# A change to a kernel

A Trainium2 kernel in raw Bass. Each change is traced through the code before it is run; then its result is given, and at the end why.

## The inputs

The reference program's inputs, by name, type and shape:

~~~text
L0_attn_a_x: float32 [4, 1024, 256]
L0_attn_a_W_q: float32 [256, 256]
L0_attn_a_W_k: float32 [256, 256]
L0_attn_a_W_v: float32 [256, 256]
L0_attn_a_W_o: float32 [256, 256]
L0_attn_a_W_down_kv: float32 [256, 64]
L0_attn_a_W_up_k: float32 [64, 256]
L0_attn_a_W_up_v: float32 [64, 256]
L0_attn_b_Wq: float32 [256, 256]
L0_attn_b_Wv: float32 [256, 256]
L0_attn_b_Wg: float32 [256, 256]
L0_attn_b_Wo: float32 [256, 256]
L0_attn_b_beta: float32 [16]
L0_attn_b_ln_gamma: float32 [256]
L0_attn_b_ln_beta: float32 [256]
L0_ffn_gate_w: float32 [256, 8]
L0_ffn_w1: float32 [8, 256, 1024]
L0_ffn_w2: float32 [8, 1024, 256]
L1_attn_a_qkv_w: float32 [768, 256]
L1_attn_a_out_w: float32 [256, 256]
L1_attn_b_Wi: float32 [256, 256]
L1_attn_b_Wf: float32 [256, 256]
L1_attn_b_Wg: float32 [256, 256]
L1_attn_b_conv_i: float32 [256, 4]
L1_attn_b_conv_f: float32 [256, 4]
L1_attn_b_g_norm_weight: float32 [256]
L1_attn_b_Wo: float32 [256, 256]
L1_ffn_U1: float32 [256, 64]
L1_ffn_V1: float32 [64, 1024]
L1_ffn_b1: float32 [1024]
L1_ffn_U2: float32 [1024, 64]
L1_ffn_V2: float32 [64, 256]
L1_ffn_b2: float32 [256]
~~~

## The kernel

This version passes the check below. Parts that the changes do not touch are left out, as marked.

~~~python
import math
import numpy as np
from contextlib import ExitStack
import concourse.bass as bass
from concourse import mybir
F32 = mybir.dt.float32
F32R = mybir.dt.float32r
BF16 = mybir.dt.bfloat16
U32 = mybir.dt.uint32
ALU = mybir.AluOpType
ACT = mybir.ActivationFunctionType
AXX = mybir.AxisListType.X
ds = bass.ds
P = 128
B, T, D = 4, 1024, 256
NT = B * T // P
TB = T // P
DC = D // P
G = 4
# ... lines 20 to 23 left out
START = 4
# ... lines 25 to 33 left out
    def sem(self, name):
        s = self.nc.alloc_semaphore(f"{self.name}_{name}")
        self.sems.append(s)
        self.all_sems.append(s)
        return s
# ... lines 39 to 54 left out
    def __init__(self, ph, X, ident, hT, ps_t, buffers=1):
        self.nc, self.X, self.ident, self.hT, self.ps_t, self.buffers = ph.nc, X, ident, hT, ps_t, buffers
# ... lines 57 to 111 left out
def skewed_turns(eng, turn):
    with eng.Fori(0, B - 1) as b:
        for h in range(2):
            turn(b * 2 + h, h, True, True)
    turn(NG - 2, 0, True, False)
    turn(NG - 1, 1, False, False)
# ... lines 118 to 133 left out
        self.tiles = self.u1, self.v1, v1_top, v1_rest, self.bias1, self.u2, self.v2, self.bias2
# ... lines 135 to 149 left out
        self.tiles = [ph.sb(n, [P, DC, D]) for n in ("wi", "wf", "wg", "wo")]
# ... lines 151 to 158 left out
def low_rank_ffn(nc, ph, X, ident, W, out=None, following=None):
# ... lines 160 to 180 left out
    with nc.Block() as block:
# ... lines 182 to 281 left out
        def _(pe):
# ... lines 283 to 296 left out
            def hidden(g, m):
# ... lines 298 to 303 left out
                for j in range(2):
                    half = slice(j * R, (j + 1) * R)
# ... lines 306 to 355 left out
def retention(nc, ph, X, ident, a, acc, raw):
# ... lines 357 to 362 left out
    S = ph.sb("S", [P, DC, GT])
# ... lines 364 to 374 left out
    sums = Rounded(ph, X, acc, raw)
# ... lines 376 to 389 left out
    with nc.Block() as block:
# ... lines 391 to 397 left out
        def _(pool):
# ... lines 399 to 402 left out
            def turn(g, more):
# ... lines 404 to 409 left out
            with pool.Fori(0, NG - 2) as g:
                turn(g, True)
            for g in (NG - 2, NG - 1):
                turn(g, False)
        @block.vector
        def _(dve):
# ... lines 416 to 435 left out
            def turn(g, h, following, more):
# ... lines 437 to 465 left out
            skewed_turns(dve, turn)
        @block.scalar
        def _(act):
# ... lines 469 to 484 left out
            def turn(g, h, following, more):
# ... lines 486 to 496 left out
            skewed_turns(act, turn)
        @block.tensor
        def _(pe):
# ... lines 500 to 521 left out
            def turn(g, h, following, more):
# ... lines 523 to 561 left out
            skewed_turns(pe, turn)
def gated_recurrence(nc, ph, X, ident, W):
# ... lines 564 to 592 left out
    with nc.Block() as block:
# ... lines 594 to 597 left out
        def _(pool):
# ... lines 599 to 602 left out
            def turn(g, more):
# ... lines 604 to 609 left out
            with pool.Fori(0, NG - 2) as g:
                turn(g, True)
            for g in (NG - 2, NG - 1):
                turn(g, False)
        @block.vector
        def _(dve):
# ... lines 616 to 633 left out
            def turn(g, h, following, more):
# ... lines 635 to 661 left out
            skewed_turns(dve, turn)
        @block.scalar
        def _(act):
# ... lines 665 to 694 left out
            def turn(g, h, following, more):
# ... lines 696 to 713 left out
            skewed_turns(act, turn)
        @block.tensor
        def _(pe):
# ... lines 717 to 733 left out
            def turn(g, h, following, more):
# ... lines 735 to 759 left out
            skewed_turns(pe, turn)
def expert_ffn(nc, ph, X, ident, a, raw, then):
    E, FF = a["L0_ffn_w1"].shape[0], a["L0_ffn_w1"].shape[2]
# ... lines 763 to 796 left out
def route(nc, ph, X, ident, a, E, R, C, KT, h_rows, acc, idxT, gT, raw):
# ... lines 798 to 804 left out
    sc, ex, pr = (ph.sb(n, [P, TB, B, E]) for n in ("sc", "ex", "pr"))
    mx, sm, rc = (ph.sb(n, [P, TB, B]) for n in ("mx", "sm", "rc"))
    PR = [ph.sb(f"PR{i}", [2 * R, TH]) for i in range(2)]
    vals, idx = ph.sb("vals", [2 * R, KT]), ph.sb("idx", [2 * R, KT], U32)
    rowf = ph.sb("rowf", [2 * R, KT])
    both = ph.sb("both", [P, 2, C, 2 * R])
# ... lines 811 to 813 left out
    ps_x = ph.ps("ps_x", [P, TB, B, E])
# ... lines 815 to 822 left out
    x_tr, x_ok, e_ok, p_ok = ph.sem("x_tr"), ph.sem("x_ok"), ph.sem("e_ok"), ph.sem("p_ok")
# ... lines 824 to 826 left out
    with nc.Block() as block:
# ... lines 828 to 855 left out
        def _(dve):
# ... lines 857 to 870 left out
            wide = lambda m: m[:, :, :].rearrange("p j b -> p (j b)").unsqueeze(2).to_broadcast([P, TB * B, E])
            flat = lambda m: m[:, :, :, :].rearrange("p j b e -> p (j b) e")
            dve.wait_ge(x_tr, START + 1)
            nc.vector.tensor_copy(flat(sc), flat(ps_x))
# ... lines 875 to 878 left out
            dve.wait_ge(e_ok, START + 1)
# ... lines 880 to 886 left out
            for r in range(KT // 8):
                now, after, eight = PR[r % 2], PR[(r + 1) % 2], slice(8 * r, 8 * r + 8)
# ... lines 889 to 892 left out
                if r < KT // 8 - 1:
                    nc.vector.match_replace(after[:, :], vals[:, eight], now[:, :], -1.0).then_inc(struck, 1)
# ... lines 895 to 913 left out
        def _(act):
# ... lines 915 to 923 left out
            nc.scalar.activation(ex[:, :, :, :], sc[:, :, :, :], ACT.Exp).then_inc(e_ok, 1)
# ... lines 925 to 927 left out
        def _(pe):
            pe.wait_ge(weights, 48)
            def score(g):
                pe.wait_ge(ln.hTok, START + (g + 1) * DC)
                pe.wait_ge(s_sb, START + g)
                for c in range(DC):
                    i = nc.tensor.matmul(ps_s[0:E, :], gate_w[:, c, :], hT[:, c, ds(g * GT, GT)],
                                         start=(c == 0), stop=(c == DC - 1))
                i.then_inc(s_mm, 1)
            ln.tensor(pe, 0)
            with pe.Fori(0, NG // 2 - 1) as p:
                for s in range(2):
                    ln.tensor(pe, p * 2 + s + 1, 1 - s)
                    score(p * 2 + s)
            ln.tensor(pe, NG - 1, 1)
            score(NG - 2)
            score(NG - 1)
            pe.wait_ge(s_sb, START + NG)
            for b in range(B):
                for j in range(TB):
                    i = nc.tensor.transpose(ps_x[:, j % G * 2 + j // G, b, :], scT[:, (b * TB + j) * P:(b * TB + j + 1) * P],
# ... lines 949 to 966 left out
def experts(nc, ph, ident, E, C, M, h_rows, acc, idxT, gT, raw, then):
# ... lines 968 to 990 left out
    def quarter(s, k):
        if k < 2:
            return [t[:, k, :] for t in (raw.w1, *w1p[s])]
        half = slice((k - 2) * M // 2, (k - 1) * M // 2)
        return [t[:, half, :] for t in (raw.w2, *w2p[s])]
    def expert_turns(eng, turn):
        for s in range(2):
            turn(s, s, s == 0, False)
        with eng.Fori(1, EP - 1) as ep:
            for s in range(2):
                turn(ep * 2 + s, s, False, False)
        for s in range(2):
            turn(E - 2 + s, s, False, s == 1)
    cells = lambda t, e: t[:, :, :].rearrange("p c (b e) -> p b c e", e=E)[:, :, :, ds(e, 1)]
    with nc.Block() as block:
# ... lines 1006 to 1073 left out
        def _(dve):
# ... lines 1075 to 1098 left out
            def turn(e, s, first, last):
# ... lines 1100 to 1110 left out
            expert_turns(dve, turn)
        @block.scalar
        def _(act):
# ... lines 1114 to 1129 left out
            def turn(e, s, first, last):
# ... lines 1131 to 1140 left out
            expert_turns(act, turn)
        @block.tensor
        def _(pe):
# ... lines 1144 to 1151 left out
            def turn(e, s, first, last):
# ... lines 1153 to 1183 left out
            expert_turns(pe, turn)
# ... lines 1185 to 1199 left out
        self.A = ph.sb("sums", [P, NT - 2 * G, D])
# ... lines 1201 to 1250 left out
def attention_decay(nc, ph, X, ident, a):
# ... lines 1252 to 1254 left out
    with ExitStack() as own:
        V = ph.sb("V", [P, B, H, TB, HD + 1])
# ... lines 1257 to 1261 left out
def attention_window(nc, name, X, ident, a, raw, held, late):
    qparts = nc.dram_tensor(f"{name}_qparts", (B * D, PARTS, T), BF16, kind="Internal").ap()
    kparts = nc.dram_tensor(f"{name}_kparts", (B * D, PARTS, TB * KBLK + NGL), BF16, kind="Internal").ap()
    OD = nc.dram_tensor(f"{name}_OD", (2, 2, B * H // 2, HD, GT), F32, kind="Internal").ap()
    OS = nc.dram_tensor(f"{name}_OS", (B * H // 2, 4, GT), F32, kind="Internal").ap()
    with ExitStack() as own:
        V = Phase(nc, own, name).sb("V", [P, B, H, TB, HD + 1])
# ... lines 1269 to 1280 left out
class SplitSets:
# ... lines 1282 to 1312 left out
    def sync(self, sp, g):
        s, b, h = g % 2, g // 2, g % 2
        def cols(k):
            return slice(P if k == 3 and h == 0 else 0, GT - P if k == 1 and h == 1 else GT)
# ... lines 1317 to 1329 left out
def project_latent(nc, ph, X, ident, a, parts, V):
# ... lines 1331 to 1349 left out
    consts, wl_mm, table_ok = ph.sem("consts"), ph.sem("wl_mm"), ph.sem("table_ok")
# ... lines 1351 to 1358 left out
    with nc.Block() as block:
# ... lines 1360 to 1388 left out
        def _(dve):
# ... lines 1390 to 1398 left out
            dve.wait_ge(table_ok, START + 2)
# ... lines 1400 to 1415 left out
        def _(act):
            ln.scalar(act, 0, 0)
            act.wait_ge(tabled, 32)
            for n, table in enumerate((falls, grows)):
                nc.scalar.mul(table[:, :], table[:, :], D ** 0.25 * math.exp(0.01 * (T // 2 - n))).then_inc(table_ok, 1)
# ... lines 1421 to 1479 left out
class SplitBlocks:
# ... lines 1481 to 1531 left out
    def sync(self, sp, g):
        s, b, h = g % 2, g // 2, g % 2
        def out(t, n, lo, tile, w):
            rows = t[b * D:(b + 1) * D, n, lo:lo + w].rearrange("(h c i) t -> c h i t", c=DC, i=HD // 2)
# ... lines 1536 to 1546 left out
def project_rotary(nc, ph, X, ident, raw, qparts, kparts, V):
# ... lines 1548 to 1562 left out
    with nc.Block() as block:
# ... lines 1564 to 1585 left out
        def _(dve):
# ... lines 1587 to 1590 left out
            def products(g, s):
                h, u = g % 2, 2 * g + s
                now = slice(h * GT, (h + 1) * GT)
# ... lines 1594 to 1611 left out
                total(g, 0)
                products(g, 1)
                if g < NG - 2:
                    ln.vector_rows(dve, g + 2)
                total(g, 1)
            split.vector(dve, NG - 1)
        @block.scalar
        def _(act):
            act.wait_ge(raw.next_in, loaded)
            for odd in range(2):
                nc.scalar.copy(wp[:, :, :, odd, :],
                               w[:, :, 0:2 * D].rearrange("p c (s n two) -> p c s n two", s=2, two=2)[:, :, :, :, odd]
                               ).then_inc(wp_ok, 1)
            ln.scalar(act, 0, 0)
            act.wait_ge(sin_in, 64)
            nc.scalar.mul(sin[:, 0, :], sin[:, 0, :], -1.0).then_inc(sin_ok, 1)
            for g in range(NG):
                b, h = g // 2, g % 2
                if g < NG - 1:
                    ln.scalar(act, g + 1, 1 - h)
                if g:
                    split.scalar_second(act, g - 1)
                for k in range(G // 2):
                    act.wait_ge(v_mm, START + g * (G // 2) + k + 1)
                    for j in range(2):
                        nc.scalar.copy(V[:, b, :, h * G + 2 * k + j, 0:HD],
                                       ps_v[:, j, :].rearrange("p (h d) -> p h d", h=H)).then_inc(v_ok, 1)
                split.scalar_first(act, g)
            split.scalar_second(act, NG - 1)
        @block.tensor
        def _(pe):
            keep_dense(nc, ident, ps_q[1][:, 0, :], 5)
            ln.tensor(pe, 0)
            pe.wait_ge(wp_ok, START + 2)
            for g in range(NG):
                h = g % 2
                pe.wait_ge(ln.hTok, START + (g + 1) * DC)
                for s in range(2):
                    pe.wait_ge(ab_ok, START + 2 * (g - 1) + s + 1)
                    for c in range(DC):
                        for k in range(DC):
                            i = nc.tensor.matmul(ps_q[s][:, c, :], wp[:, k, s, c, :], hT[:, h, k, :],
                                                 start=(k == 0), stop=(k == DC - 1))
                    i.then_inc(q_mm, 1)
                    if s == 0 and g < NG - 1:
                        ln.tensor(pe, g + 1)
                for k in range(G // 2):
                    pe.wait_ge(v_ok, START + g * G + 2 * k)
                    for j in range(2):
                        t = (2 * k + j) * P
                        for c in range(DC):
                            i = nc.tensor.matmul(ps_v[:, j, :], hT[:, h, c, t:t + P], w[:, c, 2 * D:3 * D],
                                                 start=(c == 0), stop=(c == DC - 1))
                    i.then_inc(v_mm, 1)
def heads_decay(nc, ph, ident, a, parts, V, OD):
    NP = B * H // 2
    U = 2 * TB
    AHEAD = U + 14
    TURN = AHEAD - U - 2
    NPB, NSD, NX = 12, 3, 3
    plus = [[ph.sb(f"plus_{n}{i}", [P, T], F32R) for n in "qk"] for i in range(4)]
    minus = [[ph.sb(f"minus_{n}{i}", [P, T], F32R) for n in "qk"] for i in range(2)]
    ones = ph.sb("ones", [2, T])
    table = ph.sb("table", [P, 2 * T - P])
    seen = ph.sb("seen", [P, P])
    SD = [ph.sb(f"SD{i}", [P, T]) for i in range(NSD)]
    DG = [ph.sb(f"DG{i}", [P, U, P]) for i in range(3)]
    mx = [ph.sb(f"mx{i}", [P, U]) for i in range(3)]
    NM = ph.sb("NM", [U, P])
    NMp = [[ph.sb(f"NM_{n}{i}", [U, P], F32R) for n in ("top", "rest")] for i in range(2)]
    PM = [ph.sb(f"PM{i}", [P, GT]) for i in range(NPB)]
    OE = [ph.sb(f"OE{i}", [P, GT]) for i in range(2)]
    ps_s = [ph.ps(f"ps_s{i}", [P, 2, GT]) for i in range(2)]
    ps_x = [ph.ps(f"ps_x{i}", [P, GT]) for i in range(NX)]
    ps_v = ph.ps("ps_v", [P, GT])
    tabled, oned = ph.dma_sem("tabled"), ph.dma_sem("oned")
    plus_in = [ph.dma_sem(f"plus_in{i}") for i in range(4)]
    minus_in = [ph.dma_sem(f"minus_in{i}") for i in range(2)]
    rows_in = [ph.dma_sem(f"rows_in{i}") for i in range(2)]
    out_to = [ph.dma_sem(f"out_to{i}") for i in range(2)]
    ones_ok, zero_ok = ph.sem("ones_ok"), ph.sem("zero_ok")
    s_mm, m_ok, dg_ok = ph.sem("s_mm"), ph.sem("m_ok"), ph.sem("dg_ok")
    x_mm, e_ok, pv_mm, ov_ok = ph.sem("x_mm"), ph.sem("e_ok"), ph.sem("pv_mm"), ph.sem("ov_ok")
    nr_ok, table_ok = ph.sem("nr_ok"), ph.sem("table_ok")
    N = NP * U
# ... lines 1697 to 1705 stand in the diff
    ROWS = 8 * 16
    with nc.Block() as block:
        @block.sync
        def _(sp):
            ph.start(sp)
            def load(p, which, tiles, done):
                qs, ks = (slice(0, T - P), slice(P, T)) if which else (slice(0, T), slice(0, T))
                n = T - P if which else T
                for r in range(2):
                    rows = slice((2 * p + r) * HD, (2 * p + r + 1) * HD)
                    q, k = (t[:, :].bitcast(F32) for t in tiles)
                    z = r * 64
                    sp.dma_start(q[z:z + 2 * HD, qs], parts[which, rows, :, qs].rearrange("d n t -> (d n) t")
                                 ).then_inc(done, 16)
                    sp.dma_start(q[z + 2 * HD:z + 3 * HD, qs], parts[which, rows, 0, qs]).then_inc(done, 16)
                    sp.dma_start(k[z:z + 2 * HD, ks], parts[2 + which, rows, 0:1, ks].to_broadcast([HD, 2, n])
                                 ).then_inc(done, 16)
                    sp.dma_start(k[z + 2 * HD:z + 3 * HD, ks], parts[2 + which, rows, 1, ks]).then_inc(done, 16)
            def maxima(p):
                sp.wait_ge(nr_ok, START + p + 1)
                for r in range(2):
                    for n in range(2):
                        for q in (plus[p % 4][0], minus[p % 2][0]):
                            z = r * 64 + SROW + n
                            sp.dma_start(q[z:z + 1, :].bitcast(F32).rearrange("a (t q) -> a t q", t=TB),
                                         NMp[p % 2][n][r * TB:(r + 1) * TB, :].bitcast(F32)).then_inc(rows_in[p % 2], 16)
            def store(p):
                sp.wait_ge(ov_ok, START + p + 1)
                for j in range(4):
                    sp.dma_start(OD[j // 2, j % 2, p, :, :], OE[p % 2][j * 32:j * 32 + HD, :]
                                 ).then_inc(out_to[p % 2], 16)
                sp.dma_start(OS[p, :, :], OE[p % 2][HD:P:32, :]
                             ).then_inc(out_to[p % 2], 16)
            load(0, 0, plus[0], plus_in[0])
            load(1, 0, plus[1], plus_in[1])
            load(0, 1, minus[0], minus_in[0])
            load(2, 0, plus[2], plus_in[2])
            maxima(0)
            for p in range(NP):
                if p >= 1:
                    sp.wait_ge(x_mm, START + use_of(p * U - 1, 1) + 1)
                if p + 3 < NP:
                    load(p + 3, 0, plus[(p + 3) % 4], plus_in[(p + 3) % 4])
                if p + 1 < NP:
                    load(p + 1, 1, minus[(p + 1) % 2], minus_in[(p + 1) % 2])
                if p >= 1:
                    store(p - 1)
                if p + 1 < NP:
                    maxima(p + 1)
            store(NP - 1)
            for s in range(2):
                sp.wait_ge(out_to[s], 5 * 16 * (NP // 2))
        @block.gpsimd
        def _(pool):
            nc.gpsimd.memset(ones[:, :], 1.0).then_inc(ones_ok, 1)
            def rest_of(p):
                pool.wait_ge(e_ok, START + turn_use(p) + 1)
                nc.gpsimd.tensor_tensor(NMp[p % 2][1][:, :], NM[:, :], NMp[p % 2][0][:, :].bitcast(F32),
                                        ALU.subtract).then_inc(nr_ok, 1)
            for i in range(N):
                p, t, r = i // U, i % U // 2, 1 - i % 2
                pool.wait_ge(m_ok, START + i + 1)
                nc.gpsimd.tensor_tensor(DG[p % 3][:, r * TB + t, :], SD[i % NSD][:, t * P:(t + 1) * P],
                                        mx[p % 3][:, r * TB + t:r * TB + t + 1].to_broadcast([P, P]),
                                        ALU.subtract).then_inc(dg_ok, 1)
                if i % U == 3 and p:
                    rest_of(p - 1)
            rest_of(NP - 1)
        @block.vector
        def _(dve):
            nc.vector.memset(ps_v[:, :], 0.0).then_inc(zero_ok, 1)
            nc.vector.memset(table[:, 0:T - P], 1.0)
            dve.wait_ge(table_ok, START + 1)
            nc.vector.scalar_tensor_tensor(table[:, T - P:T], seen[:, :], 1.0, table[:, T - P:T],
                                           ALU.add, ALU.max)
            dve.drain()
            for i in range(N):
                p, t, r = i // U, i % U // 2, 1 - i % 2
                dve.wait_ge(s_mm, START + i + 1)
                if i >= NSD:
                    dve.wait_ge(dg_ok, START + i + 1 - NSD)
                nc.vector.tensor_tensor_reduce(SD[i % NSD][:, :],
                                               ps_s[i % 2][:, :, :].rearrange("p a n -> p (a n)"),
                                               table[:, (TB - 1 - t) * P:(TB - 1 - t) * P + T], 1.0, -3e38,
                                               ALU.mult, ALU.max, accum_out=mx[p % 3][:, r * TB + t:r * TB + t + 1]
                                               ).then_inc(m_ok, 1)
        @block.scalar
        def _(act):
            def negated(p):
                u = turn_use(p)
                act.wait_ge(x_mm, START + u + 1)
                if p >= 2:
                    act.wait_ge(rows_in[p % 2], ROWS * (p // 2))
                if p:
                    act.wait_ge(nr_ok, START + p)
# ... lines 1801 to 1809 stand in the diff
            def collect(p):
                act.wait_ge(pv_mm, START + (p + 1) * TB)
                if p >= 2:
                    act.wait_ge(out_to[p % 2], 5 * 16 * (p // 2))
                nc.scalar.copy(OE[p % 2][:, :], ps_v[:, :]).then_inc(ov_ok, 1)
            act.dma_start(table[:, T - P:], a["decay"][:, T - P:]).then_inc(tabled, 16)
            act.dma_start(seen[:, :], a["masks"][:, 0:P]).then_inc(tabled, 16)
            act.wait_ge(tabled, 32)
            nc.scalar.activation(table[:, T - P:], table[:, T - P:], ACT.Square, scale=D ** 0.5).then_inc(table_ok, 1)
            act.wait_ge(ones_ok, START + 1)
            for _, k in plus + minus:
                for r in range(2):
                    act.dma_start(k[r * 64 + SROW:r * 64 + MROW, :].bitcast(F32), ones[:, :]).then_inc(oned, 16)
            negated(0)
            for i in range(N):
                if (i + TURN) % U == 0 and (i + TURN) // U < NP:
                    negated((i + TURN) // U)
                exps(i)
                if i % U == 1 and i >= U:
                    collect(i // U - 1)
            collect(NP - 1)
        @block.tensor
        def _(pe):
            def score(i, half):
                p, t, r = i // U, i % U // 2, 1 - i % 2
                q, k = plus[p % 4]
                if half == 0:
                    if i % U == 0:
                        pe.wait_ge(plus_in[p % 4], LOADS * (p // 4 + 1))
                    if i >= 2:
                        pe.wait_ge(m_ok, START + i - 1)
                x = nc.tensor.matmul(ps_s[i % 2][:, half, :], q[at(r), t * P:(t + 1) * P],
                                     k[at(r), half * GT:(half + 1) * GT], start=True, stop=True)
                if half == 1:
                    x.then_inc(s_mm, 1)
            def turned(p):
                u = turn_use(p)
                pe.wait_ge(m_ok, START + (p + 1) * U)
# ... lines 1848 to 1857 stand in the diff
                    pe.wait_ge(e_ok, START + u + 1 - NX)
                bank = ps_x[u % NX]
                cut = min(max(t - half * G, 0), G) * P
                after = min(max(t + 1 - half * G, 0), G) * P
                for (q, k), lo, hi in ((minus[p % 2], 0, cut), (plus[p % 4], after, GT)):
# ... lines 1863 to 1882 stand in the diff
                                             PM[w % NPB][:, :], start=(t == 0), stop=(t == TB - 1),
                                             tile_position=(0, j * 32))
                x.then_inc(pv_mm, 1)
            keep_dense(nc, ident, ps_x[NX - 1][:, :], 10)
            for i in range(AHEAD):
                for half in range(2):
                    score(i, half)
                nc.tensor.matmul(ps_x[NX - 1][:, 0:2 * P], ident[:, :],
                                 ident[:, :].unsqueeze(1).to_broadcast([P, 2, P]), start=True, stop=True)
                if i == U + 2:
                    turned(0)
            pe.wait_ge(oned, 16 * 12)
            pe.wait_ge(zero_ok, START + 1)
            for i in range(N):
# ... lines 1897 to 1911 stand in the diff
def heads_window(nc, ph, ident, a, qparts, kparts, V, out):
    OD, OS = out
    NP = B * H // 2
    U = 2 * TB
    AHEAD = 2 * U + U // 2
    NST, NS, NX = 5, 3, 4
    WS = 2 * KBLK
    LATE = 2
    Q = [ph.sb(f"Q{i}", [P, 2, T], BF16) for i in range(NST)]
    KX = TB * KBLK
    KW = KX + NGL
    K = [ph.sb(f"K{i}", [P, 2, KX + 32], BF16) for i in range(NST)]
    table = ph.sb("table", [P, 2, WS])
    near = ph.sb("near", [P, P])
    signs = ph.sb("signs", [P, 3, P])
    hide = ph.sb("hide", [P, 2, GT], BF16)
    same = ph.sb("same", [P, P], BF16)
    SD = [ph.sb(f"SD{i}", [P, WS]) for i in range(NS)]
    mx = [ph.sb(f"mx{i}", [P, U]) for i in range(3)]
    NM, NR = ph.sb("NM", [U, P]), ph.sb("NR", [U, P])
    NMp = [[ph.sb(f"NM_{n}{i}", [U, P], BF16) for n in range(PARTS)] for i in range(2)]
    PM = [ph.sb(f"PM{i}", [P, U // 2, GT]) for i in range(2)]
    PG = [ph.sb(f"PG{i}", [P, GT]) for i in range(2)]
    VG = ph.sb("VG", [P, NP, P])
    OE = [ph.sb(f"OE{i}", [P, GT]) for i in range(2)]
    ps_s = [ph.ps(f"ps_s{i}", [P, GT]) for i in range(NS)]
    ps_x = [ph.ps(f"ps_x{i}", [P, GT]) for i in range(NX)]
    ps_v = ph.ps("ps_v", [P, GT])
    tabled, globals_in = ph.dma_sem("tabled"), ph.dma_sem("globals_in")
    st_in = [ph.dma_sem(f"st_in{i}") for i in range(NST)]
    rows_in = [ph.dma_sem(f"rows_in{i}") for i in range(2)]
    out_to = [ph.dma_sem(f"out_to{i}") for i in range(2)]
    ones_ok, clear_ok = ph.sem("ones_ok"), ph.sem("clear_ok")
    sign_ok, sign_mm, hide_ok = ph.sem("sign_ok"), ph.sem("sign_mm"), ph.sem("hide_ok")
    s_mm, m_ok, x_mm, e_ok = ph.sem("s_mm"), ph.sem("m_ok"), ph.sem("x_mm"), ph.sem("e_ok")
    nr_ok, pv_mm, ov_ok = ph.sem("nr_ok"), ph.sem("pv_mm"), ph.sem("ov_ok")
    N = NP * U
    MAXIMA, GLOBALS = 7, 4
    def use_of(p, k):
        return LATE + 10 * p - max(p - (NP - LATE), 0) + k - (k > MAXIMA and p >= NP - LATE)
    def score_use(p, r, block):
        return use_of(p, (0, 2, 5, 8)[block] + r)
    def global_use(p):
        return use_of(p, GLOBALS)
    def turn_use(p):
        return use_of(p - LATE, MAXIMA) if p >= LATE else p
    def last_use(p):
        return score_use(p, 1, 3)
    LOADS = 9 * 16
    ROWS = 2 * PARTS * 16
    with nc.Block() as block:
        @block.sync
        def _(sp):
            ph.start(sp)
            def load(p):
                s = p % NST
                q, k, done = Q[s], K[s], st_in[s]
                rows = slice(2 * p * HD, 2 * (p + 1) * HD)
                both = lambda t: t.rearrange("(r d) t -> d r t", r=2)
                sp.dma_start(q[0:3 * HD, :, :], qparts[rows, :, :].rearrange("(r d) n t -> (d n) r t", r=2)
                             ).then_inc(done, 16)
                sp.dma_start(q[5 * HD:6 * HD, :, :], both(qparts[rows, 0, :])).then_inc(done, 16)
                sp.dma_start(k[5 * HD:6 * HD, :, 0:KW], both(kparts[rows, 2, :])).then_inc(done, 16)
                for r in range(2):
                    one = slice((2 * p + r) * HD, (2 * p + r + 1) * HD)
                    sp.dma_start(k[0:3 * HD, r, 0:KW], kparts[one, 0:1, :].to_broadcast([HD, 3, KW])
                                 ).then_inc(done, 16)
                    sp.dma_start(q[3 * HD:5 * HD, r, :], qparts[one, 0:2, :]).then_inc(done, 16)
                    sp.dma_start(k[3 * HD:5 * HD, r, 0:KW], kparts[one, 1:2, :].to_broadcast([HD, 2, KW])
                                 ).then_inc(done, 16)
            def store(p):
                sp.wait_ge(ov_ok, START + p + 1)
                for j in range(4):
                    sp.dma_start(OD[j // 2, j % 2, p, :, :], OE[p % 2][j * 32:j * 32 + HD, :]
                                 ).then_inc(out_to[p % 2], 16)
                sp.dma_start(OS[p, :, :], OE[p % 2][HD:P:32, :]).then_inc(out_to[p % 2], 16)
            for p in range(NST):
                load(p)
            sp.wait_ge(clear_ok, START + 3 + NST)
            for half in range(2):
# ... lines 1992 to 1996 left out
            for p in range(NP):
                if p + NST < NP:
                    sp.wait_ge(x_mm, START + last_use(p) + 1)
# ... lines 2000 to 2006 left out
        def _(pool):
# ... lines 2008 to 2015 left out
            def maxima(p):
                pool.wait_ge(e_ok, START + turn_use(p) + 1)
                top, mid, low = NMp[p % 2]
                nc.gpsimd.tensor_tensor(NR[:, :], NM[:, :], top[:, :], ALU.subtract).then_inc(nr_ok, 1)
                pool.wait_ge(nr_ok, START + 3 * p + 1)
                nc.gpsimd.tensor_copy(mid[:, :], NR[:, :]).then_inc(nr_ok, 1)
                pool.wait_ge(nr_ok, START + 3 * p + 2)
                nc.gpsimd.tensor_tensor(low[:, :], NR[:, :], mid[:, :], ALU.subtract).then_inc(nr_ok, 1)
                pool.wait_ge(nr_ok, START + 3 * p + 3)
                for n in range(PARTS):
                    for r in range(2):
                        pool.dma_start(Q[p % NST][96 + n:97 + n, r, :].rearrange("a (t q) -> a t q", t=TB),
                                       NMp[p % 2][n][r * TB:(r + 1) * TB, :]).then_inc(rows_in[p % 2], 16)
# ... lines 2029 to 2031 left out
        def _(dve):
# ... lines 2033 to 2036 left out
            for i in range(N):
                p, t, r = i // U, i % U // 2, 1 - i % 2
                n = WS if t else P
                mask = near[:, :] if t == 0 else table[:, 1 if t >= 2 else 0, :]
                dve.wait_ge(s_mm, START + i + 1)
                nc.vector.tensor_tensor_reduce(SD[i % NS][:, 0:n], ps_s[i % NS][:, 0:n], mask, 1.0, -3e38,
                                               ALU.add, ALU.max,
                                               accum_out=mx[p % 3][:, r * TB + t:r * TB + t + 1]).then_inc(m_ok, 1)
        @block.scalar
        def _(act):
            masks = a["masks"].rearrange("p (m k) -> p m k", m=3)
            act.dma_start(near[:, :], masks[:, 0, 0:P]).then_inc(tabled, 16)
# ... lines 2049 to 2052 left out
            def negated(p):
                u = turn_use(p)
                act.wait_ge(x_mm, START + u + 1)
                if p >= 2:
                    act.wait_ge(rows_in[p % 2], ROWS * (p // 2))
                if p:
                    act.wait_ge(nr_ok, START + 3 * p)
                nc.scalar.activation(NMp[p % 2][0][:, :], ps_x[u % NX][0:U, 0:P], ACT.Copy, scale=-1.0)
                nc.scalar.activation(NM[:, :], ps_x[u % NX][0:U, 0:P], ACT.Copy, scale=-1.0).then_inc(e_ok, 1)
            def exps(p, r, blk):
                u = score_use(p, r, blk)
                n = GT if blk < 3 else GT - P
                act.wait_ge(x_mm, START + u + 1)
                if p >= 2:
                    act.wait_ge(pv_mm, START + p - 1)
                nc.scalar.activation(PM[p % 2][:, 2 * blk + r, 0:n], ps_x[u % NX][:, 0:n], ACT.Exp, scale=HD ** -0.5
                                     ).then_inc(e_ok, 1)
            def global_exps(p):
                u = global_use(p)
                act.wait_ge(x_mm, START + u + 1)
                nc.scalar.activation(PG[p % 2][:, 2 * P:], ps_x[u % NX][:, 2 * P:], ACT.Exp, scale=HD ** -0.5)
                nc.scalar.activation(PG[p % 2][64:P, 0:2 * P], ps_x[u % NX][64:P, 0:2 * P], ACT.Exp, scale=HD ** -0.5
                                     ).then_inc(e_ok, 1)
# ... lines 2076 to 2081 left out
            nc.scalar.activation(signs[:, 0, :], near[:, :], ACT.Copy, scale=1.0 / 3e38)
# ... lines 2083 to 2086 left out
            for n, order in enumerate(((0, 1, 0, 2), (0, 2, 0, 2))):
                for k, m in enumerate(order):
                    x = nc.scalar.activation(hide[:, n, k * P:(k + 1) * P], ps_x[NX - 1][:, m * P:(m + 1) * P],
# ... lines 2090 to 2107 left out
        def _(pe):
            def score(i):
                p, t, r = i // U, i % U // 2, 1 - i % 2
                q, k = Q[p % NST], K[p % NST]
                if i % U == 0:
                    pe.wait_ge(st_in[p % NST], LOADS * (p // NST + 1))
                if i >= NS:
                    pe.wait_ge(m_ok, START + i + 1 - NS)
                if t:
                    x = nc.tensor.matmul(ps_s[i % NS][:, 0:WS], q[0:96, r, t * P:(t + 1) * P],
                                         k[0:96, r, (t - 1) * KBLK:(t + 1) * KBLK], start=True, stop=True)
                else:
                    x = nc.tensor.matmul(ps_s[i % NS][:, 0:P], q[0:96, r, 0:P], k[0:96, r, NGL:KBLK],
                                         start=True, stop=True)
                x.then_inc(s_mm, 1)
            def bank_free(u):
                if u >= NX:
                    pe.wait_ge(e_ok, START + u + 1 - NX)
            def turned(p):
# ... lines 2127 to 2129 left out
                nc.tensor.transpose(ps_x[u % NX][0:U, 0:P], mx[p % 3][:, :], ident[:, :]).then_inc(x_mm, 1)
            def hidden(p, r, blk):
                u = score_use(p, r, blk)
                bank_free(u)
                nc.tensor.matmul(ps_x[u % NX][:, :], same[:, :], hide[:, min(blk, 1), :], start=True, stop=False)
            def shifted(p, r, blk, n):
                t = 2 * blk + n
                q, k = Q[p % NST], K[p % NST]
                bank = ps_x[score_use(p, r, blk) % NX]
                w = min(2, TB - t) * P
                x = nc.tensor.matmul(bank[:, 2 * n * P:2 * n * P + w],
                                     k[0:99, r, t * KBLK + NGL:(t + 1) * KBLK], q[0:99, r, t * P:t * P + w],
                                     start=False, stop=(n == 1))
                if n == 1:
                    x.then_inc(x_mm, 1)
            def global_scores(p):
# ... lines 2146 to 2148 left out
                for half in range(2):
                    lo = 0 if half else 2 * P
                    for r in range(2):
                        at = (2 * half + r) * 32
                        x = nc.tensor.matmul(ps_x[u % NX][at:at + 32, lo:], k[0:99, r, KX:KX + 32],
                                             q[0:99, r, half * GT + lo:(half + 1) * GT], start=True, stop=True,
                                             tile_position=(0, at))
                x.then_inc(x_mm, 1)
            def global_values(p):
                if p == 0:
                    pe.wait_ge(globals_in, 16 * 4)
                pe.wait_ge(e_ok, START + last_use(p) + 1)
                pe.wait_ge(ov_ok, START + p)
                nc.tensor.matmul(ps_v[:, :], VG[:, p, :], PG[p % 2][:, :], start=True, stop=False)
            def values(p, t):
                n = t % 2 * 2 * P
                for half in range(2):
                    lo, hi = max(t * P, half * GT), min((t + 2) * P, (half + 1) * GT)
                    if lo < hi:
                        for r in range(2):
                            j, head = 2 * r + half, 2 * p + r
                            x = nc.tensor.matmul(ps_v[j * 32:j * 32 + HD + 1, lo - half * GT:hi - half * GT],
                                                 V[:, head // H, head % H, t, :],
                                                 PM[p % 2][:, t // 2 * 2 + r, n + lo - t * P:n + hi - t * P],
                                                 start=False, stop=(t == (3 if half == 0 else 7)),
                                                 tile_position=(0, j * 32))
                if t == TB - 1:
                    x.then_inc(pv_mm, 1)
            pe.wait_ge(sign_ok, START + 1)
            for m in range(3):
                x = nc.tensor.transpose(ps_x[NX - 1][:, m * P:(m + 1) * P], signs[:, m, :], ident[:, :])
            x.then_inc(sign_mm, 1)
            for i in range(AHEAD):
                score(i)
# ... lines 2183 to 2187 left out
            for p in range(NP):
                pe.wait_ge(rows_in[p % 2], ROWS * (p // 2 + 1))
                for j in range(U):
# ... lines 2191 to 2193 left out
                    if p * U + j + AHEAD < N:
                        score(p * U + j + AHEAD)
                    shifted(p, r, blk, n)
# ... lines 2197 to 2210 left out
def project_heads(nc, ph, X, ident, w, OD, following=None):
# ... lines 2212 to 2214 left out
    sums, rc = ph.sb("sums", [P, GT]), ph.sb("rc", [P, GT])
# ... lines 2216 to 2319 left out
        ident = top.sb("ident", [P, P])
# ... lines 2321 to 2382 left out
~~~

## The check

Each version is built for the chip and then run in the instruction-level simulator with its race detector on. The run must end, and the outputs must be finite and agree with the reference within bounds. A version can fail by a data race, a semaphore race, a deadlock, NaN or inf, wrong values, a read of memory that it has not written, or a refusal by the build. The simulator fills memory that was never written with NaN and refuses most reads of bytes that still belong to an earlier tile.

## Change 1, to the kernel above

~~~diff
--- before.py
+++ after.py
@@ -1697,9 +1697,11 @@
     OD, OS = OD
     at = lambda r: slice(r * 64, r * 64 + SROW)
     with_m = lambda r: slice(r * 64, r * 64 + MROW)
-    def use_of(i, half):
+    def use_of(i, turn):
         turns = min((i + TURN) // U + 1, NP)
-        return 2 * i + half + turns
+        return 2 * i + turn + turns
+    def turn_of(t, half):
+        return half ^ (t // G)
     def turn_use(p):
         return 2 * max(p * U - TURN, 0) + p if p else 0
     LOADS = 4 * 2 * 16
@@ -1801,9 +1803,9 @@
                 nc.scalar.activation(NMp[p % 2][0][:, :], ps_x[u % NX][0:U, 0:P], ACT.Copy, scale=-1.0)
                 nc.scalar.activation(NM[:, :], ps_x[u % NX][0:U, 0:P], ACT.Copy, scale=-1.0).then_inc(e_ok, 1)
             def exps(i):
-                for half in range(2):
-                    u, n = use_of(i, half), 2 * i + half
-                    act.wait_ge(x_mm, START + u + 1)
+                act.wait_ge(x_mm, START + use_of(i, 1) + 1)
+                for turn in range(2):
+                    u, n = use_of(i, turn), 2 * i + turn
                     if n >= NPB:
                         act.wait_ge(pv_mm, START + (n - NPB) // 4 + 1)
                     nc.scalar.activation(PM[n % NPB][:, :], ps_x[u % NX][:, :], ACT.Exp).then_inc(e_ok, 1)
@@ -1848,10 +1850,10 @@
                 if u >= NX:
                     pe.wait_ge(e_ok, START + u + 1 - NX)
                 nc.tensor.transpose(ps_x[u % NX][0:U, 0:P], mx[p % 3][:, :], ident[:, :]).then_inc(x_mm, 1)
-            def shifted(i, half):
+            def shifted(i, turn):
                 p, t, r = i // U, i % U // 2, i % 2
-                u = use_of(i, half)
-                if half == 0 and i % U == 0:
+                u, half = use_of(i, turn), turn_of(t, turn)
+                if turn == 0 and i % U == 0:
                     pe.wait_ge(minus_in[p % 2], LOADS * (p // 2 + 1))
                     pe.wait_ge(rows_in[p % 2], ROWS * (p // 2 + 1))
                 if u >= NX:
@@ -1863,20 +1865,23 @@
                     if lo < hi:
                         x = nc.tensor.matmul(bank[:, lo:hi], k[with_m(r), t * P:(t + 1) * P],
                                              q[with_m(r), half * GT + lo:half * GT + hi], start=True, stop=True)
-                if cut == after:
+                if turn == 1:
                     x.then_inc(x_mm, 1)
-            def diagonal(i):
+            def diagonal(i, z):
                 p, t, r = i // U, i % U // 2, i % 2
-                u = use_of(i, t // G)
+                u = use_of(i, 0)
+                at_z = slice(z, z + P // 2)
+                lo = t % G * P + z
                 pe.wait_ge(dg_ok, START + p * U + 2 * t + 2 - r)
-                nc.tensor.transpose(ps_x[u % NX][:, t % G * P:(t % G + 1) * P], DG[p % 3][:, r * TB + t, :],
-                                    ident[:, :]).then_inc(x_mm, 1)
+                return nc.tensor.transpose(ps_x[u % NX][:, lo:lo + P // 2], DG[p % 3][at_z, r * TB + t, :],
+                                           ident[at_z, at_z])
             def values(p, t):
                 for r in range(2):
                     n = 2 * p + r
                     for half in range(2):
-                        j, w = 2 * r + half, 4 * (p * TB + t) + 2 * r + half
-                        pe.wait_ge(e_ok, START + use_of(2 * (p * TB + t) + r, half) + 1)
+                        j, turn = 2 * r + half, turn_of(t, half)
+                        w = 4 * (p * TB + t) + 2 * r + turn
+                        pe.wait_ge(e_ok, START + use_of(2 * (p * TB + t) + r, turn) + 1)
                         if t == 0:
                             pe.wait_ge(ov_ok, START + p)
                         x = nc.tensor.matmul(ps_v[j * 32:j * 32 + HD + 1, :], V[:, n // H, n % H, t, :],
@@ -1897,15 +1902,15 @@
                 ahead = i + AHEAD
                 if (i + TURN) % U == 0 and (i + TURN) // U < NP:
                     turned((i + TURN) // U)
-                diag = i % U // 2 // G
-                for half in range(2):
-                    if ahead < N:
-                        score(ahead, half)
-                    shifted(i, half)
-                    if half == diag and diag == 0:
-                        diagonal(i)
-                if diag == 1:
-                    diagonal(i)
+                near, far = i % 2 * 64, (1 - i % 2) * 64
+                if ahead < N:
+                    score(ahead, 0)
+                shifted(i, 0)
+                diagonal(i, near)
+                if ahead < N:
+                    score(ahead, 1)
+                shifted(i, 1)
+                diagonal(i, far).then_inc(x_mm, 1)
                 if i % 2 == 1 and i >= 3:
                     values((i - 3) // U, (i - 3) % U // 2)
             values(NP - 1, TB - 1)
~~~

### Trace

1. The hunks in the diff's order.
 - `use_of(i, turn)` renames an argument; `turn_of(t, half)` is new and maps half to turn by `half ^ (t // G)`.
 - `exps` waits once on `x_mm`, for turn 1, then runs both turns; touches `ps_x`, `PM`, `e_ok`.
 - `shifted(i, turn)` picks its half by `turn_of`, touches `ps_x`, and its `x_mm` increment moves to `turn == 1`.
 - `diagonal(i, z)` transposes 64 partitions of `DG` into 64 columns of `ps_x`, with a 64 by 64 block of `ident`, and returns the instruction.
 - `values` takes its `PM` slot and its `e_ok` value by turn.
 - The main PE loop is now score 0, shifted 0, diagonal near, score 1, shifted 1, diagonal far with the `x_mm` increment.

2. Numbering. T=1024, so TB=8, U=16, AHEAD=30, TURN=12, N=NP·16, NX=3. `use_of(0,0)` = 0+0+1 = 1, `use_of(0,1)` = 2. `turn_use(0)` = 0. At i=4, (4+12)%16=0, so `turned(1)` runs first: `turn_use(1)` = 2·4+1 = 9. `use_of(3,1)` = 7+1 = 8 and `use_of(4,0)` = 8+2 = 10. The sequence 8, 9, 10 has no gap. At the last i the `min(…, NP)` holds the count of turns at NP. The formula's value is unchanged.

3. Does each half get exactly one turn? t<4: t//G=0, so turn 0 is half 0 and turn 1 is half 1. t≥4: turn 0 is half 1, turn 1 is half 0. XOR is its own inverse, so `turn_of(t, turn)` in `shifted` and `turn_of(t, half)` in `values` agree. Turn 0 is always the half with the diagonal block, which is why `diagonal` uses `use_of(i, 0)`.

4. Columns written per bank. Turn 0, t=0: cut 0, after 128: plus writes 128..512. t=3: cut 384, after 512: minus writes 0..384. t=5, half 1: cut 128, after 256: both pieces. The gap is t%G·128 wide 128, filled by `lo = t % G * P + z` with z=0 and 64. Turn 1, t=2, half 1: cut 0, after 0: plus writes 0..512. Turn 1, t=6, half 0: cut=512, after=512: minus writes 0..512. So `x` is bound at every `if turn == 1`, and every column that `exps` reads is written.

5. Are the 64-wide transposes right? `DG` holds queries on partitions and keys on the free axis, since `score` uses `q[...]` as the stationary operand. `DG[p % 3][at_z, r * TB + t, :]` is [64, 128]; its transpose is [128 keys, 64 queries], and the output is `ps_x[:, lo:lo+64]`. The Trainium skill's TensorE page gives `out = in.T @ identity`; `ident[at_z, at_z]` is a diagonal block of an identity, [64, 64], starting at the same partition z as the data. z is 0 or 64, an admitted row start. Query z+k lands at column lo+k. Output is fp32 like the input, inside one bank. `start` flags could clear written-bits of the bank, but no matmul in `ps_x` accumulates, so no partial sum is lost.

6. `x_mm` counts. Each i gives two increments: `shifted(i,1)` and the far diagonal. Before, the off-diagonal half and the diagonal gave two. Could a reader pass early, since the first increment now belongs to the bank numbered u1? At i=0, after `turned(0)` the count is START+1; shifted 1 brings START+2; the far diagonal START+3. `exps(0)` waits for START+`use_of(0,1)`+1 = START+3, thus both. The near diagonal and shifted 0 carry no increment, but precede them; the skill says matmuls complete in program order. `negated(1)` waits START+10: `turned(1)` is the tenth in order. The sync queue's wait names turn 1 of the last i of a pair. No printed wait names turn 0 alone.

7. Does the combined wait deadlock with bank reuse? PE turn 0 at i without a turn between needs use 2i−3, turn 1 of i−2; turn 1 needs turn 0 of i−1. With `turned` between (i=4): use 9 needs 6 = turn 1 of i=2; use 10 needs 7 = turn 0 of i=3; use 11 needs 8 = turn 1 of i=3. All are `exps` of earlier i, whose two `x_mm` increments are issued before PE gets to i. No wait inside i needs `exps(i)`. ACT reads bank u0 only after the far diagonal, and PE rewrites that bank only after `e_ok` counts it. No bank conflict with ACT.

8. `PM` slots. `exps` writes n=2i+turn. `values` reads w=4(p·TB+t)+2r+turn, i.e. 2i+turn for i=2(p·TB+t)+r. t=5, half 0: turn 1, slot of the second activation, which read bank u1 holding half 0. Consistent, and the `e_ok` threshold is that same use. Reuse: i=6, n=12 waits `pv_mm` 1, issued by `values(0,0)` at PE i=3. i=7 waits the same. i=8 needs two, issued at PE i=5. Those values need `exps` up to 3, so no cycle.

9. `DG` timing. The near diagonal waits `dg_ok` ≥ START+p·U+2t+2−r. Pool item 2t+1−r has r'=r, so the count matches. The wait stands before `score(ahead,1)`; could this starve the pool? Item i needs a score issued 30 trips earlier, and score 1 of `ahead` is not needed for it. The pool's rewriting of a `DG` cell comes 48 items later, gated by `s_mm` of a score issued many trips after the far diagonal. Closed.

10. Row tiles and one bank. `shifted(i,·)` and the near diagonal use row tile i%2·64. `score(ahead,·)` has r=1−ahead%2, and AHEAD is even, so it uses the other tile, the far one. The far diagonal writes bank u0 from the far tile, after the near tile wrote u0. The PSUM page warns that different row tiles must not write one bank at the same time, and in-order start is no barrier. Can they overlap? Between them stand `score(ahead,1)`, 512 columns on the far tile, and `shifted(i,1)`, 512 columns on the near tile. Shifted 1 shares the near tile and follows the near diagonal; the far diagonal starts no earlier than shifted 1. In the tail (ahead ≥ N) only shifted 1 stands between, but it still queues behind the near diagonal on that tile.

11. The other overlaps. The far diagonal (u0) beside shifted 1 (u1) is two banks. The next trip's `shifted(i+1,0)` uses the far tile and bank u0+2 mod 3, another bank; `score(ahead+1,0)` writes `ps_s`. `values` and `turned` take all 128 rows. So step 10's pair is the only shared bank, kept apart by the interposed matmul.

12. Legality and names. `near`, `far`, `at_z`, `lo` are local; `at` is untouched. No new memory. The rest of the `values` call uses `w`, `j`, `n`, `t`, all bound.

13. Weighing. Numbering, half mapping, column coverage and slots close. The riskiest access is the far transpose into bank u0 from the other row tile; `shifted(i, 1)`, standing between the two diagonals, closes it, with a small doubt over how strictly that pair is judged. The forecast is a pass.

Verdict before the run: it passes the check (chance of passing: 80 in 100).

### Result

The version failed with a data race.

~~~text
PsumBankConflict: PSUM bank conflict (core 0): PE WRITE(s0Ah_ps_x1) and the earlier PE WRITE(s0Ah_ps_x1) both use PSUM bank 5, partitions 0-31, and nothing orders them: the earlier instruction is PE instruction #280 and engine PE is only synchronized with PE instructions through #273. PSUM collision: two Tensor Engine matmuls from different row tiles (stationary operands at SBUF partitions 0 and 64, tiling mode 64x128) write the same PSUM bank quadrant (partitions 0-127 and 0-127) without ordering. The PE array runs different row tiles of one tiling mode concurrently; on trn2 this is NRT error 1004 (PSUM_COLLISION) at 4 or more fp32 columns per matmul and silently wrong sums at 1-2 columns.
Prior Instruction I-7646 :  PE Matmult wait:S[s0Ah_dg_ok]>=6 out=[dt.float32@s0Ah_ps_x1_set:[[512, 128], [1, 64]]] in=[dt.float32@top_ident_set:[[128, 64], [1, 64]], dt.float32@s0Ah_DG0_set:[[2048, 64], [1, 128]]] start_tensor_calc=True stop_tensor_calc=True is_transpose=True tile_size=(64, 128) tile_position=(0, 0) 
Current Instruction I-7650 :  PE Matmult wait:S[s0Ah_dg_ok]>=6 out=[dt.float32@s0Ah_ps_x1_set+64:[[512, 128], [1, 64]]] in=[dt.float32@top_ident_set+8256:[[128, 64], [1, 64]], dt.float32@s0Ah_DG0_set+131072:[[2048, 64], [1, 128]]] start_tensor_calc=True stop_tensor_calc=True is_transpose=True tile_size=(64, 128) tile_position=(64, 0)  update:S[s0Ah_x_mm]++1
~~~

## Trying a fix

Step 10 names this pair: near diagonal (#280, I-7646, tile (0, 0)), far diagonal (I-7650, tile (64, 0)), both in `ps_x1` at i=0. Its queueing is no ordering; PE is synchronized only through #273. A PE wait counting the near transpose is needed; x_mm can supply it.

~~~diff
--- before.py
+++ after.py
@@ -1866,6 +1866,4 @@
                         x = nc.tensor.matmul(bank[:, lo:hi], k[with_m(r), t * P:(t + 1) * P],
                                              q[with_m(r), half * GT + lo:half * GT + hi], start=True, stop=True)
-                if turn == 1:
-                    x.then_inc(x_mm, 1)
             def diagonal(i, z):
                 p, t, r = i // U, i % U // 2, i % 2
@@ -1907,8 +1905,9 @@
                     score(ahead, 0)
                 shifted(i, 0)
-                diagonal(i, near)
+                diagonal(i, near).then_inc(x_mm, 1)
                 if ahead < N:
                     score(ahead, 1)
                 shifted(i, 1)
+                pe.wait_ge(x_mm, START + use_of(i, 0) + 1)
                 diagonal(i, far).then_inc(x_mm, 1)
                 if i % 2 == 1 and i >= 3:
~~~

The near transpose brings `x_mm` to START + `use_of(i, 0)` + 1, so the new wait orders it, and `shifted(i, 0)` before it, ahead of the far one. There are still two increments per i, and every printed reader keeps its threshold. The waited increment is already issued, so no cycle arises. The remaining risk is that `shifted(i, 1)` is now published only by the later far transpose, on another row tile; matmuls complete in program order, which favours a pass. Chance of passing: 87 in 100.

The patched version passed the check.

The pass confirms that a PE wait on a near-diagonal increment orders the pair, and the patch cures the fault; the patched version was not run on a chip. The cause's "A PE wait counting the near transpose is needed" is too narrow: a wait on `shifted(i, 1)`'s existing increment would also order it, untested here. The patch keeps the far transpose free to overlap `shifted(i, 1)`, but no longer the near one.

## Why change 1 failed

The deciding rule is in the message and on the Trainium skill's PSUM page: different row tiles may not access one bank at the same time, and software must synchronize them. Disjoint columns do not help. Before the change one full-height transpose wrote the block. Whether a chip would collide is unclear (not run): `shifted(i, 1)` stands on the near tile in between, and its start does not show that earlier writes have drained.

The trace in hindsight. Step 10 went wrong, though it found the exact pair. It wrote that "in-order start is no barrier", then closed on "the far diagonal starts no earlier than shifted 1". That is an order of starts. The Trainium skill's TensorE page says that one matmul's drain overlaps the next one's fill, so a later start does not show earlier writes finished. Between the two diagonals the printed loop has no PE wait on the near one or on anything that completes after it, which was enough to forecast the failure. Steps 11 and 13 rest on the same false closing.

Step 11 was also false in two places. `shifted(i, 0)` and the far diagonal share a bank across row tiles too; the patched version's wait covers that pair as well, since the near transpose completes after `shifted(i, 0)`. And the next trip is not always at u0+2: with `turned(1)` between i=3 and i=4, turn 0 goes from use 7 to use 10, the same bank. That one is harmless, as the printed `e_ok` wait before use 10 waits for use 7's `exps`, which follow the far diagonal's `x_mm`.

Step 7's "use 2i−3" leaves out the turns that `use_of` adds; the use meant is still turn 1 of i−2, so its conclusion stands.

To carry over. When a full-height matmul or transpose is split into row tiles of one tiling mode that write one PSUM bank in the same 32-partition quadrant, look between them for an explicit drain on PE, or for a semaphore raised by the earlier tile's instruction, or by one that completes after it, and waited on before the later tile's; an interposed matmul alone orders starts and does not replace that wait or drain.
